# A change to a kernel

A Trainium2 kernel in raw Bass. Each change is traced through the code before it is run; then its result is given, and at the end why.

## The inputs

From the reference program:

~~~python
kernel_name = 'mk_macaron_d1_jaxref_r8_368061'
_drawn_inputs = setup_inputs
def setup_inputs(seed: int=0):
    np.random.seed(seed)
    _w = jnp.asarray
    def _L0_attn_setup():
        import jax, jax.numpy as jnp
        import numpy as np
        B, T, D = (8, 512, 128)
        def log_g(x):
            return jnp.where(x >= 0, jnp.log(jnp.maximum(x, 0) + 0.5), -jax.nn.softplus(-x))
        key = jax.random.key(seed)
        kx, kf, ki, kh = jax.random.split(key, 4)
        s = 1.0 / np.sqrt(D).astype(np.float32)
        return {'x': jax.random.normal(kx, (B, T, D), dtype=jnp.float32), 'Wf': jax.random.normal(kf, (D, D), dtype=jnp.float32) * s, 'Wi': jax.random.normal(ki, (D, D), dtype=jnp.float32) * s, 'Wh': jax.random.normal(kh, (D, D), dtype=jnp.float32) * s}
    _L0_attn_in = _L0_attn_setup()
    def _L0_ffn_setup():
        import jax, jax.numpy as jnp
        import numpy as np
        EPS = 1e-08
        def _ternary_linear(x, w):
            alpha = jnp.mean(jnp.abs(w))
            w_t = jnp.sign(w) * (jnp.abs(w) > 0.5 * alpha).astype(w.dtype)
            w_q = w + jax.lax.stop_gradient(w_t - w)
            d = x.shape[-1]
            rms = jnp.sqrt(jnp.sum(x * x, axis=-1, keepdims=True)) / jnp.sqrt(jnp.asarray(d, x.dtype))
            x_norm = x / (rms + EPS)
            return jnp.einsum('bsd,fd->bsf', x_norm, w_q)
        key = jax.random.key(seed)
        k1, k2, k3 = jax.random.split(key, 3)
        d_model, d_ff = (128, 512)
        B, S = (4, 512)
        x = jax.random.normal(k1, (B, S, d_model), dtype=jnp.float32)
        w_up = jax.random.normal(k2, (d_ff, d_model), dtype=jnp.float32) * 0.02
        w_down = jax.random.normal(k3, (d_model, d_ff), dtype=jnp.float32) * 0.02
        return {'x': x, 'w_up': w_up, 'w_down': w_down}
    _L0_ffn_in = _L0_ffn_setup()
    _d = {'L0_attn_x': _L0_attn_in['x'], 'L0_attn_Wf': _L0_attn_in['Wf'], 'L0_attn_Wi': _L0_attn_in['Wi'], 'L0_attn_Wh': _L0_attn_in['Wh'], 'L0_ffn_w_up': _L0_ffn_in['w_up'], 'L0_ffn_w_down': _L0_ffn_in['w_down']}
    _x0 = _d['L0_attn_x']
    _d['L0_attn_x'] = jax.random.normal(jax.random.fold_in(jax.random.key(seed), 1), (32, 256, 128), dtype=_x0.dtype)
    del _x0
    return _d
def setup_inputs(seed=0):
    import zlib
    import numpy as np
    out = dict(_drawn_inputs(seed))
    spreads = {}
    factors = {}
    for name, (base, spread) in spreads.items():
        noise = np.random.default_rng([zlib.crc32(name.encode()), seed]).standard_normal(out[name].shape)
        drawn = base * np.exp(spread * noise) if base else spread * noise
        out[name] = jnp.asarray(drawn.astype(out[name].dtype))
    for name, factor in factors.items():
        out[name] = (out[name] * factor).astype(out[name].dtype)
    return out
~~~

## The kernel

This version passes the check below. Parts that the changes do not touch are left out, as marked.

~~~python
from contextlib import ExitStack
import concourse.bass as bass
from concourse import mybir
F32 = mybir.dt.float32
F16 = mybir.dt.float16
BF16 = mybir.dt.bfloat16
ALU = mybir.AluOpType
ACT = mybir.ActivationFunctionType
AXIS = mybir.AxisListType
P = 128
TILES = 4
GT = TILES * P
LN_EPS = 1e-5
RMS_EPS = 1e-8
H_SPLIT = 0.5
XN_SPLIT = 4096.0
POOL_TILES = 2
BY_ACT = 4
HALF = P // 2
OFF_DIAGONAL = -float(2 ** 60)
def build_macaron(nc, x_in, w_f, w_i, w_h, w_up, w_down, x_out):
    batch, seq, d = x_in.shape
# ... lines 23 to 25 left out
    groups = tiles // TILES
    assert d == P and chunks == 4 and GT % seq == 0 and groups % 2 == 0
    x_src = x_in.rearrange("b s d -> (b s) d").rearrange("(n p) d -> p n d", p=P)
    x_dst = x_out.rearrange("b s d -> (b s) d").rearrange("(n p) d -> p n d", p=P)
    with ExitStack() as ctx:
        def sb(name, shape, dt=F32):
            return ctx.enter_context(nc.sbuf_tensor(name, shape, dt))
        def sem(name):
            return ctx.enter_context(nc.semaphore(name))
        X = sb("X", [P, tiles, d])
# ... lines 36 to 41 left out
        up_raw = sb("up_raw", [P, chunks, d])
        down_raw = sb("down_raw", [P, dff])
        gate_raw = sb("gate_raw", [P, 3, d])
        below = sb("below", [P, 2, dff])
        abs_junk = sb("abs_junk", [P, 2, dff])
        abs_sum = sb("abs_sum", [P, 2])
        limit = sb("limit", [P, 4])
        up_w = sb("up_w", [P, dff], F16)
        down_w = sb("down_w", [P, chunks, d], F16)
        down_w_half = sb("down_w_half", [P, chunks, d], F16)
        gate_w = sb("gate_w", [P, 3, d])
        st = sb("st", [P, 3, 2, TILES, 6])
        mv = [sb(f"mv{l}", [P, tiles, 4]) for l in range(3)]
        neg_mean = [sb(f"neg_mean{l}", [P, tiles]) for l in range(3)]
        shift = [None, sb("shift1", [P, tiles]), sb("shift2", [P, 2 * TILES])]
        rstd1 = sb("rstd1", [P, tiles])
        scale = [sb("scale0", [P, tiles, 2]), None, sb("scale2", [P, tiles, 2])]
        var_eps = sb("var_eps", [P, 2, TILES])
        root = [sb(f"root{l}", [P, 2, TILES, 4]) for l in range(3)]
        den = [sb(f"den{l}", [P, 2, TILES, 2]) for l in range(3)]
        xn = sb("xn", [P, 2, TILES, d])
        xt_hi = sb("xt_hi", [P, 2, GT], F16)
        xt_lo = sb("xt_lo", [P, 2, GT], F16)
        h_hi = sb("h_hi", [P, 2, chunks, GT], F16)
        h_lo = sb("h_lo", [P, 2, chunks, GT], F16)
        square_junk = sb("square_junk", [P, 2, TILES, P], BF16)
        ssq = sb("ssq", [P, 2, TILES])
        rms = sb("rms", [P, 2, TILES])
        rms_den = sb("rms_den", [P, 4, TILES])
        y_scale = sb("y_scale", [P, 4, TILES])
        xt = sb("xt", [P, 2, GT])
        sig_h = sb("sig_h", [P, 2, GT])
        sig_i = sb("sig_i", [P, 2, GT])
        cand = sb("cand", [P, 2, GT])
        inject = sb("inject", [P, 2, GT])
        hidden = sb("hidden", [P, 2, GT])
        T = ctx.enter_context(nc.psum_tensor("T", [P, GT], F32))
        G = ctx.enter_context(nc.psum_tensor("G", [P, TILES, P], F32))
        U01 = ctx.enter_context(nc.psum_tensor("U01", [P, 2, GT], F32))
        U23 = ctx.enter_context(nc.psum_tensor("U23", [P, 2, GT], F32))
        Y = ctx.enter_context(nc.psum_tensor("Y", [P, 2, TILES, d], F32))
        U = [U01, U23]
        Z = [[U01[:, 0, :], U01[:, 1, :], U23[:, 0, :]],
             [U23[:, 1, :], Y[:, 0].rearrange("p t d -> p (t d)"), Y[:, 1].rearrange("p t d -> p (t d)")]]
        O = G
        def z(g):
            if g == 1:
                return [Z[1][0], Z[0][0], Z[0][1]]
            return [Z[0][0], Z[1][1], Z[0][2]] if g == 2 else Z[g % 2]
        LAST = 2 * groups - 1
        scaled = cand[:, 0, :].rearrange("p (t d) -> p t d", d=d)
        def gram_of(F):
            return T[:].rearrange("p (t e) -> p t e", e=P) if F == LAST else G
        def down_tile(F, t):
            return U01[:, t // 2, t % 2 * d:(t % 2 + 1) * d] if F == LAST else Y[:, F % 2, t, :]
        total = [G[:, 0, 0:1], U23[:, 1, 0:1]]
        x_loaded = [sem(f"x_loaded{g}") for g in range(groups)]
        x_stored = sem("x_stored")
        w_up_loaded, w_down_loaded, w_gate_loaded = sem("w_up_loaded"), sem("w_down_loaded"), sem("w_gate_loaded")
        consts_set, ident_zero, floor_set = sem("consts_set"), sem("ident_zero"), sem("floor_set")
        wsum_done, wtotal_done, limit_done = sem("wsum_done"), sem("wtotal_done"), sem("limit_done")
        mask_done = sem("mask_done")
        below_done, ternary_done = sem("below_done"), sem("ternary_done")
        down_limit, below_down = sem("down_limit"), sem("below_down")
        w_turned, gate_taken = sem("w_turned"), sem("gate_taken")
        var_first, den_first, xn_first = sem("var_first"), sem("den_first"), sem("xn_first")
        stats_done = [sem(f"stats_done{l}") for l in range(3)]
        mv_done = [sem(f"mv_done{l}") for l in range(3)]
        var_set = [sem(f"var_set{l}") for l in range(3)]
        root_done = [sem(f"root_done{l}") for l in range(3)]
        den_done = [sem(f"den_done{l}") for l in range(3)]
        rstd_done = [sem(f"rstd_done{l}") for l in range(3)]
        shift_done = [None, sem("shift_done1"), sem("shift_done2")]
        xn_act_ready = sem("xn_act_ready")
        xn_ready, xt_ready, xt_taken, hi_ready = sem("xn_ready"), sem("xt_ready"), sem("xt_taken"), sem("hi_ready")
        up_ready, gelu_done = sem("up_ready"), sem("gelu_done")
        h_hi_done, h_lo_done, w_halved = sem("h_hi_done"), sem("h_lo_done"), sem("w_halved")
        gram_done, ssq_done, rms_ready = sem("gram_done"), sem("ssq_done"), sem("rms_ready")
        rms_den_done, y_scale_done = sem("rms_den_done"), sem("y_scale_done")
        down_done, ffn_added, last_added = sem("down_done"), sem("ffn_added"), sem("last_added")
        scaled_done, pool_added, rows_added = sem("scaled_done"), sem("pool_added"), sem("rows_added")
        last_down = sem("last_down")
        gate_ready, sig_done, cand_done = sem("gate_ready"), sem("sig_done"), sem("cand_done")
        inject_done, scan_done = sem("inject_done"), sem("scan_done")
        turned_back, rnn_added = sem("turned_back"), sem("rnn_added")
        block = ctx.enter_context(nc.Block())
        def cols(g, n=TILES):
            return slice(g * TILES, g * TILES + n)
        def rides_with(F):
            l, k = (0, F) if F < groups else (2, F - groups)
            return (l, k + 5) if k + 5 < groups else None
        def rider(l, g):
            return None if g < 5 else g - 5 if l == 0 else g - 5 + groups
        alone = [F for F in range(2 * groups) if not rides_with(F)]
        def rstd(l, c):
            return rstd1[:, c:c + 1] if l == 1 else scale[l][:, c, 0:1]
        def y_factor(F, t):
            if not rides_with(F):
                return y_scale[:, F % 4, t:t + 1]
            l, g = rides_with(F)
            return scale[l][:, g * TILES + t, 1:2]
        def y_ready(engine, F):
            if rides_with(F):
                l, g = rides_with(F)
                engine.wait_ge(rstd_done[l], g + 1)
            else:
                engine.wait_ge(y_scale_done, alone.index(F) + 1)
        def by_both(n):
            return groups + 2 <= n <= 2 * groups
        def of_ffn(F):
            return F % groups
        def diagonal_by_max(F):
            return F >= 2 * groups - 4 or F == groups - 2
        def up_within_down(F):
            return 2 * groups - 4 <= F < LAST
        @block.sync
        def _(sp):
            for g in range(groups):
                sp.dma_start(X[:, cols(g), :], x_src[:, cols(g), :]).then_inc(x_loaded[g], 16)
                if g == 1:
                    sp.dma_start(up_raw[:], w_up.rearrange("(c p) d -> p c d", p=P)).then_inc(w_up_loaded, 16)
                    sp.dma_start(down_raw[:], w_down).then_inc(w_down_loaded, 16)
                    for n, w in enumerate((w_h, w_i, w_f)):
                        sp.dma_start(gate_raw[:, n, :], w).then_inc(w_gate_loaded, 16)
            for g in range(groups - 2):
                sp.wait_ge(ffn_added, groups + g + 1)
                sp.dma_start(x_dst[:, cols(g), :], X[:, cols(g), :]).then_inc(x_stored, 16)
            sp.wait_ge(last_added, 1)
            sp.dma_start(x_dst[:, tiles - 4:tiles - 2, :], X[:, tiles - 4:tiles - 2, :]).then_inc(x_stored, 16)
            sp.wait_ge(pool_added, 1)
            sp.dma_start(x_dst[:, tiles - 8:tiles - 6, :], X[:, tiles - 8:tiles - 6, :]).then_inc(x_stored, 16)
            sp.wait_ge(rows_added, 1)
            sp.dma_start(x_dst[:, tiles - 6:tiles - 4, :], X[:, tiles - 6:tiles - 4, :]).then_inc(x_stored, 16)
            sp.wait_ge(x_stored, 16 * (groups + 2))
        @block.gpsimd
        def _(pool):
            eng = nc.gpsimd
            eng.memset(ident[:], 0.0).then_inc(ident_zero, 1)
            eng.memset(ones[:], 1.0).then_inc(consts_set, 1)
            eng.memset(half[:], 0.5).then_inc(consts_set, 1)
            eng.memset(minus_half[:], -0.5).then_inc(consts_set, 1)
            pool.wait_ge(ident_zero, 1)
            eng.affine_select(out=ident[:], in_=ident[:], compare_op=ALU.not_equal, fill=1.0, base=0,
                              pattern=[[-1, P]], channel_multiplier=1).then_inc(consts_set, 1)
            def gram_constants():
                eng.memset(ident16[:], 0.0).then_inc(ident_zero, 1)
                eng.memset(off_diag[:], OFF_DIAGONAL).then_inc(ident_zero, 1)
                pool.wait_ge(ident_zero, 3)
                eng.affine_select(out=ident16[:], in_=ident16[:], compare_op=ALU.not_equal, fill=1.0, base=0,
                                  pattern=[[-1, P]], channel_multiplier=1).then_inc(consts_set, 1)
                for n in range(2):
                    eng.affine_select(out=off_diag[:], in_=off_diag[:], compare_op=ALU.not_equal, fill=0.0, base=-n * HALF,
                                      pattern=[[0, TILES], [-1, HALF]], channel_multiplier=1).then_inc(mask_done, 1)
                    pool.wait_ge(mask_done, n + 1)
            def ln_moments(l, g):
                pool.wait_ge(mv_done[l], g + 1)
                eng.tensor_scalar(mv[l][:, cols(g), 2], mv[l][:, cols(g), 1], RMS_EPS ** 2, LN_EPS * RMS_EPS ** 2,
                                  ALU.mult, ALU.add).then_inc(var_set[l], 1)
                eng.tensor_scalar(neg_mean[l][:, cols(g)], mv[l][:, cols(g), 0], -1.0, 1.0,
                                  ALU.mult, ALU.mult).then_inc(var_set[l], 1)
            def ln_roots(l, g):
                F = rider(l, g)
                w = 2 if F is None else 3
                pool.wait_ge(var_set[l], 2 * (g if l == 0 else g + 1))
                if F is not None:
                    pool.wait_ge(ssq_done, F + 1)
                eng.tensor_tensor(root[l][:, g % 2, :, 0:w], mv[l][:, cols(g), 1:1 + w], half[:, :, 0:w],
                                  ALU.pow).then_inc(root_done[l], 1)
                pool.wait_ge(root_done[l], g + 1)
                if F is None:
                    eng.tensor_tensor(den[l][:, g % 2, :, 0], root[l][:, g % 2, :, 0], root[l][:, g % 2, :, 1],
                                      ALU.add).then_inc(den_done[l], 1)
                else:
                    pool.wait_ge(floor_set, 2)
                    eng.tensor_tensor(den[l][:, g % 2], root[l][:, g % 2, :, 0::2], root[l][:, g % 2, :, 1::2],
                                      ALU.add).then_inc(den_done[l], 1)
            def first_roots():
                pool.wait_ge(var_first, 1)
                eng.tensor_tensor(root[0][:, 0, :, 0:2], mv[0][:, cols(0), 1:3], half[:, :, 0:2], ALU.pow).then_inc(root_done[0], 1)
            def rnn_scales(g):
                pool.wait_ge(var_set[1], 2 * (g + 1))
                eng.tensor_tensor(rstd1[:, cols(g)], var_eps[:, g % 2, :], minus_half[:],
                                  ALU.pow).then_inc(rstd_done[1], 1)
                pool.wait_ge(rstd_done[1], g + 1)
                eng.tensor_tensor(shift[1][:, cols(g)], neg_mean[1][:, cols(g)], rstd1[:, cols(g)],
                                  ALU.mult).then_inc(shift_done[1], 1)
            def norm(n):
                l, g = divmod(n, groups)
                pool.wait_ge(rstd_done[l], g + 1)
                if n >= 2:
                    pool.wait_ge(xt_ready, n - 1)
                for t in range(POOL_TILES if by_both(n) else TILES):
                    c = g * TILES + t
                    m = eng.tensor_scalar(xn[:, n % 2, t, :], X[:, c, :], neg_mean[l][:, c:c + 1], rstd(l, c),
                                          ALU.add, ALU.mult)
                m.then_inc(xn_ready, 1)
            def rms_step(F):
                par = F % 2
                pool.wait_ge(ssq_done, F + 1)
                eng.tensor_tensor(rms[:, par, :], ssq[:, par, :], half[:, :, 0], ALU.pow).then_inc(rms_ready, 1)
                pool.wait_ge(rms_ready, alone.index(F) + 1)
                eng.tensor_scalar(rms_den[:, F % 4, :], rms[:, par, :], 2.0 / dff ** 0.5, 2.0 * H_SPLIT * RMS_EPS,
                                  ALU.mult, ALU.add).then_inc(rms_den_done, 1)
            def inject_step(g):
                pool.wait_ge(cand_done, g + 1)
                pool.wait_ge(sig_done, 3 * g + 2)
                if g >= 2:
                    pool.wait_ge(scan_done, g - 1)
                eng.tensor_tensor(inject[:, g % 2, :], sig_i[:, g % 2, :], cand[:, g % 2, :], ALU.mult).then_inc(inject_done, 1)
            gram_constants()
            for l in (0, 2):
                eng.memset(root[l][:, :, :, 3], 2.0 * H_SPLIT * RMS_EPS).then_inc(floor_set, 1)
            first_roots()
            ln_moments(0, 1)
            ln_roots(0, 1)
            norm(1)
            ln_moments(0, 2)
            ln_roots(0, 2)
            for g in range(2, 4):
                ln_moments(0, g + 1)
                norm(g)
                ln_roots(0, g + 1)
            norm(4)
            ln_moments(0, 5)
            ln_roots(0, 5)
            ln_moments(0, 6)
            for s in range(3, groups + 12):
                k, r = s, s - groups
                if k < groups - 3:
                    ln_roots(0, k + 3)
                elif k < groups:
                    rms_step(k - 2)
                if r != 1:
                    norm(s + 2)
                if r == 0:
                    rms_step(groups - 2)
                if r >= 0:
                    inject_step(r)
                if r == 0:
                    norm(s + 3)
                if r == 1:
                    rms_step(groups - 1)
                if s >= 12:
                    rnn_scales(s - 12)
                if k + 4 < groups:
                    ln_moments(0, k + 4)
            norm(2 * groups - 2)
            inject_step(groups - 4)
            norm(2 * groups - 1)
            ln_roots(2, 0)
            inject_step(groups - 3)
            norm(2 * groups)
            inject_step(groups - 2)
            ln_roots(2, 1)
            inject_step(groups - 1)
            norm(2 * groups + 1)
            ln_roots(2, 2)
            for q in range(groups):
                if 3 <= q < groups - 3:
                    ln_roots(2, q + 3)
                elif groups - 3 <= q:
                    rms_step(groups + q - 2)
                if q + 2 < groups:
                    norm(2 * groups + q + 2)
                if q < 3:
                    ln_roots(2, q + 3)
                if q < groups - 4:
                    ln_moments(2, q + 4)
            rms_step(2 * groups - 2)
            rms_step(2 * groups - 1)
            pool.wait_ge(scaled_done, 1)
            eng.tensor_tensor(X[:, tiles - 8:tiles - 6, :], X[:, tiles - 8:tiles - 6, :], scaled[:, 0:2, :], ALU.add).then_inc(pool_added, 1)
        @block.scalar
        def _(act):
            eng = nc.scalar
            act.preload_act_table(ACT.Gelu)
            def weight_sum(n):
                act.wait_ge((w_up_loaded, w_down_loaded)[n], 16)
                eng.activation(abs_junk[:, n, :], down_raw[:] if n else up_raw[:].rearrange("p c d -> p (c d)"), ACT.Abs,
                               accum_out=abs_sum[:, n:n + 1]).then_inc(wsum_done, 1)
            def high_part(F):
                n = F if F < groups else F + groups
                act.wait_ge(xt_ready, n + 1)
                if F >= 2:
                    act.wait_ge(up_ready, 2 * F - 2)
                eng.mul(xt_hi[:, F % 2, :], T[:], XN_SPLIT).then_inc(hi_ready, 1)
            def rnn_moments(g):
                act.wait_ge(mv_done[1], g + 1)
                if g >= 2:
                    act.wait_ge(rstd_done[1], g - 1)
                eng.activation(var_eps[:, g % 2, :], mv[1][:, cols(g), 1], ACT.Copy, bias=LN_EPS).then_inc(var_set[1], 1)
                eng.mul(neg_mean[1][:, cols(g)], mv[1][:, cols(g), 0], -1.0).then_inc(var_set[1], 1)
            def last_moments(g):
                act.wait_ge(mv_done[2], g + 1)
                eng.activation(mv[2][:, cols(g), 2], mv[2][:, cols(g), 1], ACT.Copy, bias=LN_EPS * RMS_EPS ** 2,
                               scale=RMS_EPS ** 2).then_inc(var_set[2], 1)
                eng.mul(neg_mean[2][:, cols(g)], mv[2][:, cols(g), 0], -1.0).then_inc(var_set[2], 1)
            def norm_tile(n, t):
                l, g = divmod(n, groups)
                act.wait_ge(shift_done[l], g + 1)
                act.wait_ge(xt_ready, n - 1)
                c = g * TILES + t
                eng.activation(xn[:, n % 2, t, :], X[:, c, :], ACT.Identity, bias=shift[l][:, c:c + 1],
                               scale=rstd(l, c)).then_inc(xn_act_ready, 1)
            def gelu(F, part):
                act.wait_ge(up_ready, 2 * F + part + 1)
                eng.activation(U[part][:], U[part][:], ACT.Gelu, scale=1.0 / XN_SPLIT).then_inc(gelu_done, 1)
            def h_high(F, part):
                act.wait_ge(gelu_done, 2 * F + part + 1)
                if F >= 2:
                    act.wait_ge(down_done, F - 1)
                eng.mul(h_hi[:, F % 2, 2 * part:2 * part + 2, :], U[part][:], H_SPLIT).then_inc(h_hi_done, 1)
            def scale_rows(F):
                y_ready(act, F)
                act.wait_ge(down_done, F + 1)
                for t in range(TILES):
                    m = eng.activation(scaled[:, t, :], down_tile(F, t), ACT.Identity, scale=y_factor(F, t))
                m.then_inc(scaled_done, 1)
            def gelu_chunk(c):
                if c == 0:
                    act.wait_ge(up_ready, 2 * LAST + 2)
                eng.activation(U[1][:, c, :], U[1][:, c, :], ACT.Gelu, scale=1.0 / XN_SPLIT).then_inc(gelu_done, 1)
            def h_high_chunk(c):
                act.wait_ge(gelu_done, 2 * LAST + 2 + c)
                eng.mul(h_hi[:, LAST % 2, 2 + c, :], U[1][:, c, :], H_SPLIT).then_inc(h_hi_done, 1)
            def copy_turned(g):
                act.wait_ge(xt_ready, groups + g + 1)
                if g >= 2:
                    act.wait_ge(gate_ready, 3 * (g - 1))
                eng.copy(xt[:, g % 2, :], T[:]).then_inc(xt_taken, 1)
            def gate(g, n):
                act.wait_ge(gate_ready, 3 * g + n + 1)
                if n == 1 and g >= 2:
                    act.wait_ge(inject_done, g - 1)
                out = (sig_h[:, g % 2, :], sig_i[:, g % 2, :], z(g)[2])[n]
                eng.activation(out, z(g)[n], ACT.Sigmoid).then_inc(sig_done, 1)
            def turned(n):
                if groups <= n < 2 * groups:
                    copy_turned(n - groups)
                elif n < 3 * groups:
                    high_part(n if n < groups else n - groups)
            def sum_squares(F):
                act.wait_ge(gram_done, F + 1)
                if not rides_with(F) and alone.index(F) >= 2:
                    act.wait_ge(rms_ready, alone.index(F) - 1)
                for t in range(TILES):
                    if rides_with(F):
                        l, g = rides_with(F)
                        m = eng.activation(square_junk[:, F % 2, t, 0:HALF], G[:, t, 0:HALF], ACT.Relu, scale=4.0 / dff,
                                           accum_out=mv[l][:, g * TILES + t, 3:4])
                    else:
                        m = eng.activation(square_junk[:, F % 2, t, 0:HALF], G[:, t, 0:HALF], ACT.Relu,
                                           accum_out=ssq[:, F % 2, t:t + 1])
                m.then_inc(ssq_done, 1)
            def ffn(F, n_next):
                gelu(F, 0)
                turned(n_next)
                h_high(F, 0)
                if F < LAST:
                    gelu(F, 1)
                    h_high(F, 1)
                else:
                    for c in range(2):
                        gelu_chunk(c)
                        h_high_chunk(c)
                if F not in (0, groups) and not diagonal_by_max(F - 1):
                    sum_squares(F - 1)
            def down_limit_step():
                eng.mul(limit[:, 3:4], total[1], -0.5 / (dff * d)).then_inc(down_limit, 1)
            def down_below():
                act.wait_ge(w_turned, 2)
                act.wait_ge(down_limit, 1)
                eng.activation(below[:, 1, :], Y[:, 1].rearrange("p t d -> p (t d)"), ACT.Sign, bias=limit[:, 3:4],
                               scale=-1.0).then_inc(below_down, 1)
                act.wait_ge(below_down, 1)
                eng.activation(below[:, 1, :], below[:, 1, :], ACT.Relu).then_inc(below_down, 1)
            weight_sum(0)
            weight_sum(1)
            act.wait_ge(wtotal_done, 2)
            down_limit_step()
            high_part(0)
            down_below()
            ffn(0, 1)
            act.wait_ge(w_turned, 3)
            eng.copy(gate_w[:], G[:, 0:3, :]).then_inc(gate_taken, 1)
            for k in range(1, groups):
                ffn(k, k + 1)
                if 11 <= k < groups - 1:
                    rnn_moments(k - 11)
            act.preload_act_table(ACT.Sigmoid)
            gate(0, 0)
            turned(groups + 1)
            gate(0, 1)
            norm_tile(groups + 2, 2)
            norm_tile(groups + 2, 3)
            gate(0, 2)
            gate(1, 0)
            turned(groups + 2)
# ... lines 440 to 480 left out
        def _(pe):
            def weight_total(n):
                pe.wait_ge(wsum_done, n + 1)
                pe.matmul(total[n], ones[:], abs_sum[:, n:n + 1], start=True, stop=True).then_inc(wtotal_done, 1)
            def turn_first():
                for t in range(TILES):
                    pe.wait_ge(xn_first, t + 1)
                    m = pe.transpose(T[:, t * P:(t + 1) * P], xn[:, 0, t, :], ident[:])
                m.then_inc(xt_ready, 1)
            def turn(n):
                pe.wait_ge(xn_ready, n)
                if by_both(n):
                    pe.wait_ge(xn_act_ready, 2 * (n - groups - 1))
                pe.wait_ge(xt_taken, n)
                for t in range(TILES):
                    m = pe.transpose(T[:, t * P:(t + 1) * P], xn[:, n % 2, t, :], ident[:])
                m.then_inc(xt_ready, 1)
# ... lines 498 to 515 left out
            def gram(F):
# ... lines 517 to 525 left out
                mask(F)
                for t in range(TILES):
                    for c in range(chunks):
                        m = products(F, t, c, t == TILES - 1 and c == chunks - 1)
                m.then_inc(gram_done, 1)
            def mask(F):
                for n in range(2):
                    pe.matmul(gram_of(F)[n * HALF:(n + 1) * HALF, :, 0:HALF], ident16[:, n * HALF:(n + 1) * HALF], off_diag[:],
                              start=True, stop=False, tile_position=(0, n * HALF))
            def products(F, t, c, last):
                for right in (h_hi, h_lo):
                    for n in range(2):
                        e = slice(t * P + n * HALF, t * P + (n + 1) * HALF)
                        m = pe.matmul(gram_of(F)[n * HALF:(n + 1) * HALF, t, 0:HALF], h_hi[:, F % 2, c, e], right[:, F % 2, c, e],
                                      start=False, stop=last and right is h_lo, tile_position=(0, n * HALF))
                return m
            def last_gram(c):
                pe.wait_ge(h_lo_done, 2 * LAST + max(c, 1))
                if c == 0:
                    mask(LAST)
                for t in range(TILES):
                    m = products(LAST, t, c, t == TILES - 1 and c == chunks - 1)
                if c == chunks - 1:
                    m.then_inc(gram_done, 1)
            def down(F, rows=range(TILES)):
                par = F % 2
                if F == 0:
                    pe.wait_ge(w_halved, 1)
                if 2 <= F < LAST and 0 in rows:
                    pe.wait_ge(ffn_added, F - 1)
                for t in rows:
                    for c in range(chunks):
                        for part, w in ((h_hi, down_w), (h_lo, down_w_half)):
                            m = pe.matmul(down_tile(F, t), part[:, par, c, t * P:(t + 1) * P], w[:, c, :],
                                          start=(c == 0 and part is h_hi), stop=(c == chunks - 1 and part is h_lo))
                    if F == LAST and t % 2 == 1:
                        m.then_inc(last_down, 1)
                if TILES - 1 in rows and F < LAST:
                    m.then_inc(down_done, 1)
            def gate(g, n):
                if n == 0:
                    pe.wait_ge(xt_taken, groups + g + 1)
                if g == 0:
                    pe.wait_ge(h_lo_done, 2 * groups - 1 if n < 2 else 2 * groups)
                elif g == 1:
                    if n == 0:
                        pe.wait_ge(h_lo_done, 2 * groups)
                    elif n == 1:
                        pe.wait_ge(cand_done, 1)
                    else:
                        pe.wait_ge(sig_done, 2)
                elif g == 2:
                    if n == 0:
                        pe.wait_ge(sig_done, 5)
                    elif n == 1:
                        pe.wait_ge(ffn_added, groups - 1)
                    else:
                        pe.wait_ge(scan_done, 1)
                elif g == 3:
                    if n == 0:
                        pe.wait_ge(cand_done, 2)
# ... lines 587 to 595 left out
            def turn_back(g):
                pe.wait_ge(scan_done, g + 1)
                if g == 0:
                    pe.wait_ge(ssq_done, groups)
                else:
                    pe.wait_ge(rnn_added, g)
                for t in range(TILES):
                    m = pe.transpose(O[:, t, :], hidden[:, g % 2, t * P:(t + 1) * P], ident[:])
                m.then_inc(turned_back, 1)
            def keep_busy(out, n):
                for _ in range(n):
                    pe.matmul(out, ones[:], ones[:], start=True, stop=True)
# ... lines 608 to 662 left out
            for k in range(1, groups):
                if not up_within_down(groups + k - 1):
                    up(groups + k, 0)
                if k + 1 < groups:
# ... lines 667 to 684 left out
        def _(dve):
            vec = nc.vector
            def up_limits():
                dve.wait_ge(wtotal_done, 1)
                for sign in range(2):
                    m = vec.tensor_scalar(limit[:, sign:sign + 1], total[0], (0.5 if sign == 0 else -0.5) / (dff * d), None,
                                          ALU.mult)
                m.then_inc(limit_done, 1)
            def down_limits():
                dve.wait_ge(down_limit, 1)
                vec.tensor_scalar(limit[:, 2:3], limit[:, 3:4], -1.0, None, ALU.mult).then_inc(limit_done, 1)
            def up_below():
                dve.wait_ge(w_turned, 1)
                dve.wait_ge(limit_done, 1)
                vec.tensor_scalar(below[:, 0, :], Y[:, 0].rearrange("p t d -> p (t d)"), limit[:, 1:2], None,
                                  ALU.is_lt).then_inc(below_done, 1)
            def ternary(n):
                if n:
                    dve.wait_ge(below_down, 2)
                    dve.wait_ge(limit_done, 2)
                else:
                    dve.wait_ge(below_done, 1)
                out = down_w[:].rearrange("p c d -> p (c d)") if n else up_w[:]
                vec.scalar_tensor_tensor(out=out, in0=Y[:, n].rearrange("p t d -> p (t d)"), scalar=limit[:, 2 * n:2 * n + 1],
                                         in1=below[:, n, :], op0=ALU.is_gt, op1=ALU.subtract).then_inc(ternary_done, 1)
            def stats(l, g, part=range(TILES)):
                dve.wait_ge(x_loaded[g], 16)
                for t in part:
                    m = vec.bn_stats(st[:, l, g % 2, t, :], X[:, g * TILES + t, :])
                if TILES - 1 in part:
                    m.then_inc(stats_done[l], 1)
            def mean_var(l, g):
                dve.wait_ge(stats_done[l], g + 1)
                for t in range(TILES):
                    m = vec.bn_aggr(mv[l][:, g * TILES + t, 0:2], st[:, l, g % 2, t, :])
                m.then_inc(mv_done[l], 1)
            def scales(l, g):
                dve.wait_ge(den_done[l], g if l == 0 else g + 1)
                if rider(l, g) is None:
                    vec.reciprocal(scale[l][:, cols(g), 0], den[l][:, g % 2, :, 0]).then_inc(rstd_done[l], 1)
                else:
                    vec.reciprocal(scale[l][:, cols(g), :], den[l][:, g % 2]).then_inc(rstd_done[l], 1)
            def shift_last(g):
                dve.wait_ge(rstd_done[2], g + 1)
                vec.tensor_tensor(shift[2][:, cols(g)], neg_mean[2][:, cols(g)], scale[2][:, cols(g), 0],
                                  ALU.mult).then_inc(shift_done[2], 1)
            def first_variances():
                dve.wait_ge(mv_done[0], 1)
                vec.tensor_scalar(mv[0][:, cols(0), 2], mv[0][:, cols(0), 1], RMS_EPS ** 2, LN_EPS * RMS_EPS ** 2,
                                  ALU.mult, ALU.add).then_inc(var_first, 1)
            def first_norm():
                dve.wait_ge(root_done[0], 1)
                vec.tensor_tensor(den[0][:, 0, :, 0], root[0][:, 0, :, 0], root[0][:, 0, :, 1],
                                  ALU.add).then_inc(den_first, 1)
                dve.wait_ge(den_first, 1)
                vec.reciprocal(scale[0][:, cols(0), 0], den[0][:, 0, :, 0]).then_inc(rstd_done[0], 1)
                dve.wait_ge(rstd_done[0], 1)
                for t in range(TILES):
                    vec.tensor_scalar(xn[:, 0, t, :], X[:, t, :], mv[0][:, t, 0:1], rstd(0, t),
                                      ALU.subtract, ALU.mult).then_inc(xn_first, 1)
            def low_part(F):
                dve.wait_ge(hi_ready, F + 1)
                vec.scalar_tensor_tensor(out=xt_lo[:, F % 2, :], in0=T[:], scalar=XN_SPLIT, in1=xt_hi[:, F % 2, :],
                                         op0=ALU.mult, op1=ALU.subtract).then_inc(xt_taken, 1)
            def h_low(F, part):
                dve.wait_ge(h_hi_done, 2 * F + part + 1)
                vec.scalar_tensor_tensor(out=h_lo[:, F % 2, 2 * part:2 * part + 2, :], in0=h_hi[:, F % 2, 2 * part:2 * part + 2, :],
                                         scalar=-1.0 / H_SPLIT, in1=U[part][:], op0=ALU.mult, op1=ALU.add).then_inc(h_lo_done, 1)
            def halve_down():
                dve.wait_ge(ternary_done, 2)
                vec.tensor_scalar(down_w_half[:], down_w[:], H_SPLIT, None, ALU.mult).then_inc(w_halved, 1)
            def h_low_chunk(c):
                dve.wait_ge(h_hi_done, 2 * LAST + 2 + c)
                vec.scalar_tensor_tensor(out=h_lo[:, LAST % 2, 2 + c, :], in0=h_hi[:, LAST % 2, 2 + c, :],
                                         scalar=-1.0 / H_SPLIT, in1=U[1][:, c, :], op0=ALU.mult, op1=ALU.add).then_inc(h_lo_done, 1)
            def sum_squares(F):
                dve.wait_ge(gram_done, F + 1)
                dve.wait_ge(rms_ready, alone.index(F) - 1)
                vec.tensor_reduce(ssq[:, F % 2, :], gram_of(F)[:, :, 0:HALF], AXIS.X, ALU.max).then_inc(ssq_done, 1)
            def scale_y(F):
                dve.wait_ge(rms_den_done, alone.index(F) + 1)
                vec.reciprocal(y_scale[:, F % 4, :], rms_den[:, F % 4, :]).then_inc(y_scale_done, 1)
            def add_ffn(F):
                y_ready(dve, F)
                if F < LAST:
                    dve.wait_ge(down_done, F + 1)
                for t in range(TILES):
                    if F == LAST:
                        dve.wait_ge(last_down, t // 2 + 1)
                    xt_ = X[:, of_ffn(F) * TILES + t, :]
                    m = vec.scalar_tensor_tensor(out=xt_, in0=down_tile(F, t), scalar=y_factor(F, t), in1=xt_,
                                                 op0=ALU.mult, op1=ALU.add)
                    if F == LAST and t % 2 == 1:
                        m.then_inc(last_added, 1)
                if F < LAST:
                    m.then_inc(ffn_added, 1)
            def add_scaled_rows():
                dve.wait_ge(scaled_done, 1)
                vec.tensor_tensor(X[:, tiles - 6:tiles - 4, :], scaled[:, 2:4, :], X[:, tiles - 6:tiles - 4, :],
                                  ALU.add).then_inc(rows_added, 1)
            def candidate(g):
                dve.wait_ge(sig_done, 3 * g + 1)
                if g >= 2:
                    dve.wait_ge(inject_done, g - 1)
                vec.scalar_tensor_tensor(out=cand[:, g % 2, :], in0=z(g)[0], scalar=0.5, in1=sig_h[:, g % 2, :],
                                         op0=ALU.add, op1=ALU.max).then_inc(cand_done, 1)
            def scan(g):
                dve.wait_ge(inject_done, g + 1)
                dve.wait_ge(sig_done, 3 * g + 3)
                if g >= 2:
                    dve.wait_ge(turned_back, g - 1)
                for b in range(GT // seq):
                    part = slice(b * seq, (b + 1) * seq)
                    m = vec.tensor_tensor_scan(hidden[:, g % 2, part], z(g)[2][:, part], inject[:, g % 2, part],
                                               0.5, ALU.mult, ALU.add)
                m.then_inc(scan_done, 1)
            def add_rnn(g):
                dve.wait_ge(turned_back, g + 1)
                vec.tensor_tensor(X[:, cols(g), :], O[:], X[:, cols(g), :], ALU.add).then_inc(rnn_added, 1)
            later = [(l, g, t) for l in (1, 2) for g in range(groups) for t in range(TILES)]
            def later_stats(s):
                room = 0 if s < groups - 9 else 1 if s < groups - 5 else 5 if groups - 4 <= s < groups else 4
                for _ in range(min(room, len(later))):
                    l, g, t = later.pop(0)
                    if t == 0:
                        dve.wait_ge(ffn_added if l == 1 else rnn_added, g + 1)
                    m = vec.bn_stats(st[:, l, g % 2, t, :], X[:, g * TILES + t, :])
                    if t == TILES - 1:
                        m.then_inc(stats_done[l], 1)
                        mean_var(l, g)
            def finish_ffn(E):
                if not rides_with(E):
                    scale_y(E)
                if E == LAST - 2:
                    scale_y(E + 1)
                add_ffn(E)
            stats(0, 0)
            mean_var(0, 0)
            first_variances()
            stats(0, 1)
            mean_var(0, 1)
            first_norm()
            up_limits()
            up_below()
            ternary(0)
            scales(0, 1)
            low_part(0)
            stats(0, 2)
            mean_var(0, 2)
            down_limits()
            stats(0, 3)
            mean_var(0, 3)
            ternary(1)
            low_part(1)
            scales(0, 2)
            h_low(0, 0)
            halve_down()
# ... lines 842 to 936 left out
def kernel(**inputs):
# ... lines 938 to 943 left out
    for name in names:
        a = np.ascontiguousarray(inputs[name])
        arrays[f"in_{name}"] = a
        args.append(nc.dram_tensor(f"in_{name}", a.shape, mybir.dt.from_np(a.dtype), kind="ExternalInput").ap())
    out = nc.dram_tensor("out_x", arrays["in_L0_attn_x"].shape, F32, kind="ExternalOutput").ap()
# ... lines 949 to 951 left out
~~~

## The check

Each version is built for the chip and then run in the instruction-level simulator with its race detector on. The run must end, and the outputs must be finite and agree with the reference within bounds. A version can fail by a data race, a semaphore race, a deadlock, NaN or inf, wrong values, a read of memory that it has not written, or a refusal by the build. The simulator fills memory that was never written with NaN and refuses most reads of bytes that still belong to an earlier tile.

## Change 1, to the kernel above

~~~diff
--- before.py
+++ after.py
@@ -69,6 +69,7 @@
         rms = sb("rms", [P, 2, TILES])
         rms_den = sb("rms_den", [P, 4, TILES])
         y_scale = sb("y_scale", [P, 4, TILES])
+        scaled_tile = sb("scaled_tile", [P, 2, d])
         xt = sb("xt", [P, 2, GT])
         sig_h = sb("sig_h", [P, 2, GT])
         sig_i = sb("sig_i", [P, 2, GT])
@@ -121,6 +122,7 @@
         down_done, ffn_added, last_added = sem("down_done"), sem("ffn_added"), sem("last_added")
         scaled_done, pool_added, rows_added = sem("scaled_done"), sem("pool_added"), sem("rows_added")
         last_down = sem("last_down")
+        tile_scaled, tile_added = sem("tile_scaled"), sem("tile_added")
         gate_ready, sig_done, cand_done = sem("gate_ready"), sem("sig_done"), sem("cand_done")
         inject_done, scan_done = sem("inject_done"), sem("scan_done")
         turned_back, rnn_added = sem("turned_back"), sem("rnn_added")
@@ -133,6 +135,7 @@
         def rider(l, g):
             return None if g < 5 else g - 5 if l == 0 else g - 5 + groups
         alone = [F for F in range(2 * groups) if not rides_with(F)]
+        shared = [F for F in range(2 * groups) if rides_with(F)]
         def rstd(l, c):
             return rstd1[:, c:c + 1] if l == 1 else scale[l][:, c, 0:1]
         def y_factor(F, t):
@@ -165,6 +168,8 @@
                         sp.dma_start(gate_raw[:, n, :], w).then_inc(w_gate_loaded, 16)
             for g in range(groups - 2):
                 sp.wait_ge(ffn_added, groups + g + 1)
+                if groups + g in shared:
+                    sp.wait_ge(tile_added, shared.index(groups + g) + 1)
                 sp.dma_start(x_dst[:, cols(g), :], X[:, cols(g), :]).then_inc(x_stored, 16)
             sp.wait_ge(last_added, 1)
             sp.dma_start(x_dst[:, tiles - 4:tiles - 2, :], X[:, tiles - 4:tiles - 2, :]).then_inc(x_stored, 16)
@@ -242,6 +247,10 @@
                 pool.wait_ge(rms_ready, alone.index(F) + 1)
                 eng.tensor_scalar(rms_den[:, F % 4, :], rms[:, par, :], 2.0 / dff ** 0.5, 2.0 * H_SPLIT * RMS_EPS,
                                   ALU.mult, ALU.add).then_inc(rms_den_done, 1)
+            def add_tile(F):
+                pool.wait_ge(tile_scaled, shared.index(F) + 1)
+                c = of_ffn(F) * TILES + TILES - 1
+                eng.tensor_tensor(X[:, c, :], X[:, c, :], scaled_tile[:, shared.index(F) % 2, :], ALU.add).then_inc(tile_added, 1)
             def inject_step(g):
                 pool.wait_ge(cand_done, g + 1)
                 pool.wait_ge(sig_done, 3 * g + 2)
@@ -281,6 +290,8 @@
                     norm(s + 3)
                 if r == 1:
                     rms_step(groups - 1)
+                if k - 3 in shared:
+                    add_tile(k - 3)
                 if s >= 12:
                     rnn_scales(s - 12)
                 if k + 4 < groups:
@@ -305,6 +316,8 @@
                     norm(2 * groups + q + 2)
                 if q < 3:
                     ln_roots(2, q + 3)
+                if q >= 3 and groups + q - 3 in shared:
+                    add_tile(groups + q - 3)
                 if q < groups - 4:
                     ln_moments(2, q + 4)
             rms_step(2 * groups - 2)
@@ -357,6 +370,13 @@
                 for t in range(TILES):
                     m = eng.activation(scaled[:, t, :], down_tile(F, t), ACT.Identity, scale=y_factor(F, t))
                 m.then_inc(scaled_done, 1)
+            def scale_tile(F):
+                y_ready(act, F)
+                act.wait_ge(down_done, F + 1)
+                if shared.index(F) >= 2:
+                    act.wait_ge(tile_added, shared.index(F) - 1)
+                eng.activation(scaled_tile[:, shared.index(F) % 2, :], down_tile(F, TILES - 1), ACT.Identity,
+                               scale=y_factor(F, TILES - 1)).then_inc(tile_scaled, 1)
             def gelu_chunk(c):
                 if c == 0:
                     act.wait_ge(up_ready, 2 * LAST + 2)
@@ -406,6 +426,8 @@
                         h_high_chunk(c)
                 if F not in (0, groups) and not diagonal_by_max(F - 1):
                     sum_squares(F - 1)
+                if F - 2 in shared and F not in (groups, groups + 1):
+                    scale_tile(F - 2)
             def down_limit_step():
                 eng.mul(limit[:, 3:4], total[1], -0.5 / (dff * d)).then_inc(down_limit, 1)
             def down_below():
@@ -553,6 +575,8 @@
                     pe.wait_ge(w_halved, 1)
                 if 2 <= F < LAST and 0 in rows:
                     pe.wait_ge(ffn_added, F - 1)
+                    if F - 2 in shared:
+                        pe.wait_ge(tile_scaled, shared.index(F - 2) + 1)
                 for t in rows:
                     for c in range(chunks):
                         for part, w in ((h_hi, down_w), (h_lo, down_w_half)):
@@ -768,7 +792,7 @@
                 y_ready(dve, F)
                 if F < LAST:
                     dve.wait_ge(down_done, F + 1)
-                for t in range(TILES):
+                for t in range(TILES - 1 if F in shared else TILES):
                     if F == LAST:
                         dve.wait_ge(last_down, t // 2 + 1)
                     xt_ = X[:, of_ffn(F) * TILES + t, :]
@@ -808,6 +832,8 @@
                     l, g, t = later.pop(0)
                     if t == 0:
                         dve.wait_ge(ffn_added if l == 1 else rnn_added, g + 1)
+                    if t == TILES - 1 and l == 1 and g in shared:
+                        dve.wait_ge(tile_added, shared.index(g) + 1)
                     m = vec.bn_stats(st[:, l, g % 2, t, :], X[:, g * TILES + t, :])
                     if t == TILES - 1:
                         m.then_inc(stats_done[l], 1)
~~~

### Trace

1. Hunks in order.
 - New SBUF `scaled_tile` [P, 2, d], 1 KiB per partition.
 - New semaphores `tile_scaled`, `tile_added`.
 - New list `shared`, the complement of `alone`.
 - `sync`: an extra `tile_added` wait before some stores.
 - Pool: `add_tile(F)` adds `scaled_tile` into tile 3 of a group of `X` and increments `tile_added`. It is called in the `s` loop under `if k - 3 in shared` and in the `q` loop under `if q >= 3 and groups + q - 3 in shared`.
 - ACT: `scale_tile(F)` reads tile 3 of `Y[:, F % 2]`, writes `scaled_tile` and increments `tile_scaled`. It is called at the end of `ffn(F + 2)`.
 - PE: `down(F)` also waits on `tile_scaled` for F - 2.
 - DVE: `add_ffn` covers three tiles for a shared F, and `later_stats` waits on `tile_added` before tile 3 for l = 1.

2. Sizes. `x_in` is (32, 256, 128), so there are 8192 rows, 64 tiles of 128 and `groups` = 16. `rides_with(F)` needs k + 5 < 16, so F = 0..10 ride with l = 0 and F = 16..26 ride with l = 2. Hence `shared` = [0..10, 16..26], with indices 0..10 and 11..21, and `alone` = [11..15, 27..31]. `LAST` = 31.

3. Operand legality. `scale_tile` is an ACT read of fp32 PSUM with a per-partition scale, writing SBUF. `add_tile` is a Pool `tensor_tensor` on SBUF operands only, so the rule that GPSIMD cannot access PSUM is respected. `scaled_tile[:, 0]` is first written by `scale_tile(0)`, and `add_tile(0)` waits `tile_scaled` >= 1, so no unwritten bytes are read.

4. Does ACT stall in the first FFN half? Take F = 2: `ffn(2)` ends with `sum_squares(1)`, then `scale_tile(0)`. That waits `rstd_done[0]` >= 6, which is `scales(0, 5)`, fed by `ln_roots(0, 5)` and `ssq_done` >= 1. `sum_squares(0)` ran in `ffn(1)`, so no cycle appears. In a middle trip, `ffn(7)` calls `scale_tile(5)`, which waits `tile_added` >= 4, the add of F = 3. Pool makes that at s = 6, where it needs `tile_scaled` >= 4 from `ffn(5)`. The last trip of this half is `ffn(12)` with `scale_tile(10)`, bringing `tile_scaled` to 11. The `ffn` exclusions 16 and 17 concern F - 2 = 14 and 15, which are not shared anyway.

5. Pool's first loop is `for s in range(3, groups + 12)`, so s = 3..27, with `k, r = s, s - groups`. The name `k` is simply s and is not capped at 15. Trips:
 - s = 3: k - 3 = 0, shared, `add_tile(0)`, wait `tile_scaled` >= 1.
 - s = 13: k - 3 = 10, `add_tile(10)`, wait >= 11, met by `ffn(12)`.
 - s = 14..18: k - 3 = 11..15, not shared, no call.
 - s = 19: k - 3 = 16, which is in `shared`, so `add_tile(16)` is issued and waits `tile_scaled` >= 12.

6. Can the wait for 12 be met at s = 19? The only increment of `tile_scaled` is in `scale_tile`. Eleven come from F = 0..10, and the twelfth is `scale_tile(16)`, which ACT reaches only at the end of `ffn(18)` and which itself waits `down_done` >= 17. `down(16)` is the seventeenth increment, and it needs the up projection of FFN 16. For that, `high_part(16)` waits `xt_ready` >= 33, and `turn(32)` waits `xn_ready` >= 32. The increment for n = 32 comes from Pool's own `norm(2 * groups)`, which stands after the whole `s` loop.

7. Is there another path that supplies it? By s = 19 Pool has issued `norm` only to about n = 21: `norm(s + 2)` gives 21, and the extra `norm(s + 3)` at r = 0 compensates for the trip skipped at r = 1. ACT's part of a norm increments `xn_act_ready`, a different semaphore, and does not replace `xn_ready`. The RNN stage stops too: at s = 19, r = 3, `inject_step(3)` has been issued, but `inject_step(4)` belongs to s = 20. `scan(4)` on DVE waits `inject_done` >= 5, `turn_back(4)` waits `scan_done` >= 5, and `add_rnn(4)` follows. The third-norm statistics of those groups wait on `rnn_added`, so `norm(32)` is only one of several things held.

8. The Pool queue is in order, and the Trainium skill describes GpSimd's queue as strict FIFO. The `pool.wait_ge` inside `add_tile(16)` therefore holds everything behind it: `rnn_scales(7)` in the same trip, then s = 20 and after. Pool waits on ACT's `scale_tile(16)`, which waits on PE's `down(16)`, which depends through `turn(32)` on Pool's later `norm(32)`. The cycle is closed and does not depend on timing. The left-out ACT and PE lines can move work around but cannot supply `norm(32)`.

9. The `q` loop also calls `add_tile` for 16..26 (q = 3..13), so F = 16..24 are named in both loops. This supports the reading that the first condition was meant for the first half only. The duplicate adds are never reached.

10. PSUM banks. `Y[:, F % 2]` is 4 x 128 fp32 = 2 KiB, one bank. DVE's `add_ffn(F)` reads tiles 0..2 there while ACT's `scale_tile(F)` reads tile 3. Both wait on `y_ready` and `down_done`, and no printed semaphore orders one after the other. The Trainium skill's PSUM page says two engines on one bank and quadrant at once collide, reads against reads included. The order of `finish_ffn` among DVE's calls is in left-out lines, so whether the two overlap is not fixed by what is printed. This is a possible conflict, and it would come early.

11. Remaining orderings on `X`. Tile 3 of a group is written by `add_tile` and read by `later_stats` after `wait_ge(tile_added, ...)`; the second norm follows those statistics. The store waits on `tile_added` as well. `down(F)` waits on `tile_scaled` before overwriting the bank, so the PE side is closed.

12. Weighing. The bank sharing of step 10 is possible on some schedules and depends on whether disjoint reads count as a conflict. The stall of steps 5 to 8 is certain on every schedule: Pool stops at s = 19 waiting for a twelfth `tile_scaled` that needs Pool's own later norms. The forecast is a deadlock, with a PSUM bank conflict as the lesser alternative.

Verdict before the run: it deadlocks (chance of passing: 3 in 100).

### Result

The version failed with a data race.

~~~text
PsumBankConflict: PSUM bank conflict (core 0): DVE READ(Y) and the earlier Activation READ(Y) both use PSUM bank 6, partitions 0-31, and nothing orders them: the earlier instruction is Activation instruction #31 and engine DVE is only synchronized with Activation instructions through #26.
Prior Instruction I-937 : ACT Activation wait:S[down_done]>=1 out=[dt.float32@scaled_tile_set:[[256, 128], [1, 128]]] in=[dt.float32@Y_set+384:[[1024, 128], [1, 128]], 0, dt.float32@scale0_set+47:[[128, 128], [1, 1]], 0] func=ActivationFunctionType.Identity  update:S[tile_scaled]++1
Current Instruction I-6160 : DVE TensorScalarPtr wait:S[down_done]>=1 out=[dt.float32@X_set:[[8192, 128], [1, 128]]] in=[dt.float32@Y_set:[[1024, 128], [1, 128]], dt.float32@scale0_set+41:[[128, 128], [1, 1]], dt.float32@X_set:[[8192, 128], [1, 128]]] op0=AluOpType.mult reverse0=False op1=AluOpType.add reverse1=False apply_transpose=False is_tensor_scalar_addr=False is_scalar_tensor_tensor=True is_tensor_tensor_scan=False negate_second_output=False 
~~~

## Trying a fix

Step 10 found it: Activation #31, I-937, is `scale_tile(0)` on `Y` tile 3; DVE I-6160 is `add_ffn(0)` on tile 0, synchronized only through #26. The readers need an order. Steps 5 to 8's deadlock is still present, so `add_tile` also needs a bound.

~~~diff
--- before.py
+++ after.py
@@ -291,5 +291,5 @@
                 if r == 1:
                     rms_step(groups - 1)
-                if k - 3 in shared:
+                if k < groups and k - 3 in shared:
                     add_tile(k - 3)
                 if s >= 12:
@@ -374,4 +374,5 @@
                 y_ready(act, F)
                 act.wait_ge(down_done, F + 1)
+                act.wait_ge(ffn_added, F + 1)
                 if shared.index(F) >= 2:
                     act.wait_ge(tile_added, shared.index(F) - 1)
~~~

`ffn_added` >= F + 1 puts the ACT read after all DVE reads of that bank, and the bound leaves F = 16..26 to the `q` loop. #26 is `h_high(2, 1)`, so DVE reaches `add_ffn(0)` without needing later ACT work. The main risk is a new deadlock, if the left-out DVE lines put a later `add_ffn(F)` behind `h_low(F + 3, 0)`; that looks unlikely. Chance of passing: 82 in 100.

The patched version passed the check.

The run confirms that both hunks together end cleanly with correct outputs; the patched version was not run on a chip. The wait in `scale_tile` cures the conflict, and what it gives up is the overlap of the two engines' reads; ACT's later work also waits for `add_ffn(F)`, as ACT's queue is in order. The order could perhaps also be set in `add_ffn`, by a wait on `tile_scaled`. The `k < groups` bound was not tested alone. The forecast's "looks unlikely" rested on left-out DVE lines; the run met no such deadlock.

## Why change 1 failed

The Trainium skill's PSUM page decides the case: two engines on one bank and quadrant at once collide, reads against reads and disjoint columns included, and the reads then mostly return wrong data. On a chip this happens whenever the two reads overlap.

Before the change DVE alone read these banks for these F, in `add_ffn`, so its own queue kept the reads apart.

The trace in hindsight. Step 10 found the pair of reads but called the conflict only possible, because of left-out lines, and step 12 made it depend on "whether disjoint reads count as a conflict". The page that step 10 cites settles that point. The printed waits of `scale_tile` and `add_ffn` contain no edge in either direction.

Step 12 then ranked the hang first because it is certain. It did not compare the times: `scale_tile(0)` runs in `ffn(2)`, while the hang needs `add_tile(16)` at s = 19, after `ffn(12)`. The conflict at F = 0 comes earlier and ended the run.

The hang of steps 5 to 8 recounts correctly, but no run showed it. The patched version does not have it, since `if k < groups and k - 3 in shared` stops the first loop's calls before F = 16.

To carry over. When part of a PSUM bank's evacuation moves to a second engine, look for a wait, or a chain of waits, that orders the two engines' reads of that bank in the same quadrant, even at disjoint columns. When two faults are found, compare at which trip each is reached.
